# A change to a kernel

A Trainium2 kernel in Tile for eight cores. Each change is traced through the code before it is run; then its result is given, and at the end why.

## The inputs

From the reference program:

~~~python
kernel_name = 'mk_seq_preln_d1_jaxref_r8_a8774b'
~~~

The reference program's inputs, by name, type and shape, before any split over the cores:

~~~text
L0_attn_x: bfloat16 [16, 512, 128]
L0_attn_delta: bfloat16 [128, 16, 1]
L0_attn_alpha: bfloat16 [128, 16, 1]
L0_attn_beta: bfloat16 [128, 16, 1]
L0_attn_gamma: bfloat16 [128, 16]
L0_attn_omega: bfloat16 [128]
L0_ffn_wqkv: bfloat16 [2, 128, 1536]
L0_ffn_q_scale: bfloat16 [2, 64]
L0_ffn_k_scale: bfloat16 [2, 64]
L0_ffn_wo: bfloat16 [2, 512, 128]
L0_ffn_ln_g: bfloat16 [2, 128]
L0_ffn_ln_b: bfloat16 [2, 128]
L0_ffn_w1: bfloat16 [2, 128, 682]
L0_ffn_b1: bfloat16 [2, 682]
L0_ffn_w2: bfloat16 [2, 341, 128]
L0_ffn_b2: bfloat16 [2, 128]
~~~

## The kernel

This version passes the check below.

~~~python
import numpy as np
import ml_dtypes
import concourse.bass as bass
from concourse import mybir
F = mybir.dt.float32
B = mybir.dt.bfloat16
ACT = mybir.ActivationFunctionType
ALU = mybir.AluOpType
AX = mybir.AxisListType
NEG = -1.0e30
def input_shard_spec():
    return {"L0_attn_x": (("core_a", "core_b", "hbm"), None, None)}
def _consts():
    p = np.arange(128)
    c = {}
    eye = np.eye(128, dtype=np.float32)
    c["ident"] = eye
    c["cmat"] = eye - 1.0 / 128
    c["oned"] = np.full((128, 128), 1.0 / 128, np.float32)
    R = np.zeros((128, 128), np.float32)
    for h in range(2):
        for d in range(32):
            R[h * 64 + d, h * 64 + d + 32] = -1.0
            R[h * 64 + d + 32, h * 64 + d] = 1.0
    c["rott"] = R.T.copy()
    ssel = np.zeros((128, 8, 32), np.float32)
    for k in range(8):
        ssel[:64, k, 2 * k] = 1
        ssel[64:, k, 2 * k + 1] = 1
    c["ssel"] = ssel.reshape(128, -1)
    q = np.arange(64)
    key = np.arange(128)
    m = np.where((key[None, :] - 64 > q[:, None]) | (key[None, :] < q[:, None]), NEG, 0.0)
    m0 = np.where(key[None, :] < 64, NEG, m)
    c["masks"] = np.concatenate([m, m], 0)
    c["masks0"] = np.concatenate([m0, m], 0)
    mtv = np.zeros((128, 10, 128), np.float32)
    for v in range(10):
        w, pr = (v // 2, v % 2) if v < 8 else (0, v - 8)
        mtv[:64, v] = m if v < 8 else m0
        mtv[64 + 8 * w + 4 * pr:64 + 8 * w + 4 * pr + 4, v] = 1
    c["mtv"] = mtv.reshape(128, -1)
    rr0 = np.zeros((128, 8, 64), np.float32)
    rr0[:64] = np.eye(64)[:, None, :]
    rr0 = rr0.reshape(128, 4, 128)
    for r in range(32):
        rr0[64 + r, r % 4] = 1
    c["rr0"] = rr0.reshape(128, -1)
    half = np.arange(0, 64, 2, dtype=np.float64)
    inv = 1.0 / 10000.0 ** (half / 64)
    t = np.arange(1024, dtype=np.float64)[:512]
    fr = inv[:, None] * t[None, :]
    base = (half + 0.4 * 64) / (1.4 * 64)
    sc = base[:, None] ** ((t[None, :] - 256) / 32.0)
    rep = lambda a: np.concatenate([a] * 4, 0)
    tabs = [np.cos(fr) * sc * 8, np.sin(fr) * sc * 8, np.cos(fr) / sc, np.sin(fr) / sc]
    c["tabs"] = np.stack([rep(a) for a in tabs], 1).reshape(128, -1)
    small = {}
    small["maskdl"] = (p[:, None] % 16 == np.arange(16)[None, :]).astype(np.float32)
    small["msel"] = (p[:, None] // 16 == np.arange(8)[None, :]).astype(np.float32)
    jj = np.arange(8)[None, :] - (p // 16)[:, None]
    small["djj"] = np.maximum(jj, 0).astype(np.float32)
    small["mjj"] = (jj >= 0).astype(np.float32)
    small["ejj"] = (jj == 0).astype(np.float32)
    small["jp1"] = np.tile(np.arange(1, 9), (128, 1)).astype(np.float32)
    small["j7"] = (7 - p // 16)[:, None].astype(np.float32)
    small["l20"] = np.full((128, 1), 20 * np.log(2.0), np.float32)
    small["eps"] = np.full((128, 1), 1e-5, np.float32)
    sel = np.zeros((128, 8, 128), np.float32)
    for g in range(8):
        for x in range(128):
            sel[16 * g + x % 16, g, x] = 1
    small["sel"] = sel.reshape(128, -1)
    return c, small
def _pack(d, dtype):
    off, parts, o = {}, [], 0
    for k, v in d.items():
        off[k] = (o, v.shape[1])
        parts.append(v)
        o += v.shape[1]
    return off, np.concatenate(parts, 1).astype(dtype)
def kernel(tc, ins, outs):
    nc = tc.nc
    V, A, G, T = nc.vector, nc.scalar, nc.gpsimd, nc.tensor
    with (
        tc.sbuf_pool(name="const", bufs=1) as cp,
        tc.psum_pool(name="ps", bufs=1) as pp,
        nc.allow_low_precision(reason="bf16 activations"),
    ):
        _body(tc, nc, V, A, G, T, cp, pp, ins, outs)
def _body(tc, nc, V, A, G, T, cp, pp, ins, outs):
    emx = tc.sbuf_pool(name="ema", bufs=1)
    wk = emx.__enter__()
    cb, cs = _consts()
    boff, bdat = _pack(cb, ml_dtypes.bfloat16)
    soff, sdat = _pack(cs, np.float32)
    bdram = nc.inline_tensor(bdat, name="cbf")
    sdram = nc.inline_tensor(sdat, name="cf32")
    def one(dt=F, n=512):
        return pp.tile([128, n], dt, tag="one", bufs=3, name="one")
    def two():
        return pp.tile([128, 2, 512], F, tag="two", bufs=2, name="two")
    xt = wk.tile([128, 8, 128], B, name="xt")
    nc.sync.dma_start(out=xt[:], in_=ins["L0_attn_x"][:, :, :].rearrange("b (c j) d -> (b c) j d", j=8))
    par = cp.tile([128, 65], B, name="par")
    for i, nm in enumerate(["delta", "alpha", "beta"]):
        nc.scalar.dma_start(out=par[:, 16 * i:16 * i + 16], in_=ins["L0_attn_" + nm][:, :, :].rearrange("d n o -> d (n o)"))
    nc.scalar.dma_start(out=par[:, 48:64], in_=ins["L0_attn_gamma"][:, :])
    nc.scalar.dma_start(out=par[:, 64:65], in_=ins["L0_attn_omega"][:].unsqueeze(1))
    sm = cp.tile([128, sdat.shape[1]], F, name="sm")
    nc.sync.dma_start(out=sm[:], in_=sdram[:, :])
    cbt = cp.tile([128, bdat.shape[1]], B, name="cbt")
    nc.sync.dma_start(out=cbt[:], in_=bdram[:, :])
    def CB(k):
        o, n = boff[k]
        return cbt[:, o:o + n]
    def CS(k):
        o, n = soff[k]
        return sm[:, o:o + n]
    ident = CB("ident")
    wqkv, wo, w1, w2, cols, b1row, b2bc = [], [], [], [], [], [], []
    for l in range(2):
        t = cp.tile([128, 1536], B, name=f"wqkv{l}")
        nc.sync.dma_start(out=t[:], in_=ins["L0_ffn_wqkv"][l, :, :])
        wqkv.append(t)
        t = cp.tile([128, 4, 128], B, name=f"wo{l}")
        nc.sync.dma_start(out=t[:], in_=ins["L0_ffn_wo"][l, :, :].rearrange("(k p) d -> p k d", p=128))
        wo.append(t)
        t = cp.tile([128, 682], B, name=f"w1{l}")
        nc.sync.dma_start(out=t[:], in_=ins["L0_ffn_w1"][l, :, :])
        w1.append(t)
        t = cp.tile([128, 3, 128], B, name=f"w2{l}")
        nc.sync.dma_start(out=t[:, 0:2, :], in_=ins["L0_ffn_w2"][l, 0:256, :].rearrange("(k p) d -> p k d", p=128))
        nc.sync.dma_start(out=t[0:85, 2, :], in_=ins["L0_ffn_w2"][l, 256:341, :])
        w2.append(t)
        t = cp.tile([128, 11], B, name=f"cols{l}")
        V.memset(t[:], 0.0)
        for h in range(2):
            nc.gpsimd.dma_start(out=t[64 * h:64 * h + 64, 0:1], in_=ins["L0_ffn_q_scale"][l, :].unsqueeze(1))
            nc.gpsimd.dma_start(out=t[64 * h:64 * h + 64, 1:2], in_=ins["L0_ffn_k_scale"][l, :].unsqueeze(1))
        nc.gpsimd.dma_start(out=t[:, 2:3], in_=ins["L0_ffn_ln_g"][l, :].unsqueeze(1))
        nc.gpsimd.dma_start(out=t[:, 3:4], in_=ins["L0_ffn_ln_b"][l, :].unsqueeze(1))
        nc.gpsimd.dma_start(out=t[:, 4:5], in_=ins["L0_ffn_b2"][l, :].unsqueeze(1))
        for ag in range(2):
            for k in range(3):
                n = 128 if k < 2 else 85
                o = 341 * ag + 128 * k
                nc.gpsimd.dma_start(out=t[0:n, 5 + 3 * ag + k:6 + 3 * ag + k], in_=ins["L0_ffn_b1"][l, o:o + n].unsqueeze(1))
        cols.append(t)
    b2b = cp.tile([128, 128], B, name="b2b")
    nc.gpsimd.dma_start(out=b2b[:], in_=ins["L0_ffn_b2"][1:2, :].broadcast_to([128, 128]))
    Rr = []
    for b in range(2):
        t = cp.tile([96, 512], B, name=f"Rr{b}")
        G.tensor_copy(t[0:64, :], CB("rr0")[0:64, :])
        Rr.append(t)
    parf = wk.tile([128, 65], F, name="parf")
    sg = wk.tile([128, 32], F, name="sg")
    A.activation(sg[:], par[:, 0:32], ACT.Sigmoid)
    A.preload_act_table_set("natural_log_exp_and_others")
    V.tensor_copy(parf[:], par[:])
    rh = wk.tile([128, 33], F, name="rh")
    qt = wk.tile([128, 16], F, name="qt")
    V.tensor_tensor(qt[:], sg[:, 0:16], sg[:, 16:32], op=ALU.mult)
    V.tensor_scalar(qt[:], qt[:], -1.0, 1.0, op0=ALU.mult, op1=ALU.add)
    A.activation(rh[:, 0:16], qt[:], ACT.Ln)
    V.tensor_tensor(rh[:, 16:32], parf[:, 32:48], parf[:, 48:64], op=ALU.mult)
    V.scalar_tensor_tensor(rh[:, 16:32], rh[:, 16:32], 0.25, sg[:, 0:16], op0=ALU.mult, op1=ALU.mult)
    V.tensor_copy(rh[:, 32:33], parf[:, 64:65])
    gp = one()
    gp3 = gp[:].rearrange("p (g n) -> p g n", g=8)
    for g in range(8):
        T.matmul(gp3[:, g, 0:33], CS("sel")[:, 128 * g:128 * g + 128], rh[:], start=True, stop=True)
    gs = wk.tile([128, 8, 33], F, name="gs")
    V.tensor_copy(gs[:], gp3[:, :, 0:33])
    lqr, cr, omr = gs[:, :, 0:16], gs[:, :, 16:32], gs[:, :, 32:33]
    mdl = CS("maskdl")
    e1 = wk.tile([128, 8, 16], F, name="e1")
    A.activation(e1[:], lqr, ACT.Exp, scale=CS("j7"))
    W1 = wk.tile([128, 128, 16], B, name="W1")
    V.tensor_tensor(W1[:], e1[:].rearrange("p g n -> p (g n)").unsqueeze(2).broadcast_to([128, 128, 16]),
                    mdl.unsqueeze(1).broadcast_to([128, 128, 16]), op=ALU.mult)
    selt = wk.tile([128, 2, 16, 8], F, name="selt")
    lcs = wk.tile([128, 2, 16], F, name="lcs")
    for i, src in enumerate([lqr, cr]):
        for nh in range(2):
            V.tensor_tensor(selt[:, i, nh::2, :], src[:, :, nh * 8:nh * 8 + 8], CS("msel").unsqueeze(1).broadcast_to([128, 8, 8]), op=ALU.mult)
    V.reduce_sum(lcs[:].rearrange("p a b -> p (a b)"), selt[:].rearrange("p a b c -> p (a b) c"), axis=AX.X)
    q8 = wk.tile([128, 16], F, name="q8")
    A.activation(q8[:], lcs[:, 0, :], ACT.Exp, scale=8.0)
    D0 = wk.tile([128, 16, 2, 64], F, name="D0")
    A.activation(D0[:].rearrange("p g b c -> p g (b c)"), q8[:].unsqueeze(2).broadcast_to([128, 16, 128]), ACT.Copy)
    G.memset(D0[:, :, :, 0:1], 0.0)
    e2 = wk.tile([128, 16, 8], F, name="e2")
    V.tensor_tensor(e2[:], lcs[:, 0, :].unsqueeze(2).broadcast_to([128, 16, 8]), CS("jp1").unsqueeze(1).broadcast_to([128, 16, 8]), op=ALU.mult)
    A.activation(e2[:], e2[:], ACT.Exp)
    V.tensor_tensor(e2[:], e2[:], lcs[:, 1, :].unsqueeze(2).broadcast_to([128, 16, 8]), op=ALU.mult)
    W2 = wk.tile([128, 16, 8, 16], B, name="W2")
    G.tensor_tensor(W2[:].rearrange("p a j d -> p (a j) d"), e2[:].rearrange("p a j -> p (a j)").unsqueeze(2).broadcast_to([128, 128, 16]),
                    mdl.unsqueeze(1).broadcast_to([128, 128, 16]), op=ALU.mult)
    k3a = wk.tile([128, 8, 8, 16], F, name="k3a")
    V.tensor_tensor(k3a[:], lqr.unsqueeze(2).broadcast_to([128, 8, 8, 16]),
                    CS("djj").unsqueeze(1).unsqueeze(3).broadcast_to([128, 8, 8, 16]), op=ALU.mult)
    A.activation(k3a[:], k3a[:], ACT.Exp)
    V.tensor_tensor(k3a[:], k3a[:], cr.unsqueeze(2).broadcast_to([128, 8, 8, 16]), op=ALU.mult)
    k3 = wk.tile([128, 8, 8], F, name="k3")
    V.reduce_sum(k3[:].rearrange("p g j -> p (g j)"), k3a[:].rearrange("p g j n -> p (g j) n"), axis=AX.X)
    V.tensor_tensor(k3[:], k3[:], CS("mjj").unsqueeze(1).broadcast_to([128, 8, 8]), op=ALU.mult)
    omt = wk.tile([128, 8, 8], F, name="omt")
    V.tensor_tensor(omt[:], omr.broadcast_to([128, 8, 8]), CS("ejj").unsqueeze(1).broadcast_to([128, 8, 8]), op=ALU.mult)
    V.tensor_tensor(k3[:], k3[:], omt[:], op=ALU.add)
    W3 = wk.tile([128, 8, 8, 16], B, name="W3")
    V.tensor_tensor(W3[:].rearrange("p g j d -> p (g j) d"), k3[:].rearrange("p g j -> p (g j)").unsqueeze(2).broadcast_to([128, 64, 16]),
                    mdl.unsqueeze(1).broadcast_to([128, 64, 16]), op=ALU.mult)
    def ln_tok(src, dst, tag):
        st = wk.tile([128, 8, 6], F, name="st" + tag)
        mv = wk.tile([128, 8, 2], F, name="mv" + tag)
        rs = wk.tile([128, 8], F, name="rs" + tag)
        for j in range(8):
            V.bn_stats(st[:, j, :], src[:, j, :])
        for j in range(8):
            V.bn_aggr(mv[:, j, :], st[:, j, :])
        A.activation(rs[:], mv[:, :, 1], ACT.Ln, bias=CS("eps"))
        A.activation(rs[:], rs[:], ACT.Exp, scale=-0.5)
        for j in range(8):
            V.tensor_scalar(dst[:, j, :], src[:, j, :], mv[:, j, 0:1], rs[:, j:j + 1], op0=ALU.subtract, op1=ALU.mult)
    xn = wk.tile([128, 8, 128], B, name="xn")
    ln_tok(xt, xn, "a")
    xnj = wk.tile([128, 8, 8, 16], B, name="xnj")
    V.tensor_copy(xnj[:], xn[:].rearrange("p j (g d) -> p g j d", g=8))
    ups = one(B, 1024)
    for g in range(8):
        T.transpose(ups[:, 128 * g:128 * g + 128], xnj[:, g, :, :].rearrange("p j d -> p (j d)"), ident)
    U = wk.tile([128, 8, 128], B, name="U")
    V.tensor_copy(U[:].rearrange("p g c -> p (g c)"), ups[:])
    H = wk.tile([128, 2056], B, name="H")
    V.memset(H[:, 0:1], 0.0)
    for half in range(2):
        sp = two()
        for i in range(8):
            gn = half * 8 + i
            T.matmul(sp[:, i // 4, (i % 4) * 128:(i % 4) * 128 + 128], W1[:, gn * 8:gn * 8 + 8, :].rearrange("p n d -> p (n d)"), U[:, gn // 2, :], start=True, stop=True)
        V.tensor_tensor_scan(H[:, 1 + half * 1024:1 + half * 1024 + 1024], D0[:].rearrange("p g b c -> p (g b c)")[:, half * 1024:half * 1024 + 1024],
                             sp[:].rearrange("p a b -> p (a b)"), 0.0, op0=ALU.mult, op1=ALU.add)
    V.memset(H[:, 0:2048].rearrange("p (a c) -> p a c", c=64)[:, :, 0:1], 0.0)
    yp = two()
    for g in range(8):
        o = yp[:, g // 4, (g % 4) * 128:(g % 4) * 128 + 128]
        T.matmul(o, U[:, g, :], W3[:, g, :, :].rearrange("p j d -> p (j d)"), start=True, stop=False)
        for nh in range(2):
            gn = 2 * g + nh
            T.matmul(o, H[:, gn * 128:gn * 128 + 128], W2[:, gn, :, :].rearrange("p j d -> p (j d)"), start=False, stop=nh == 1)
    x1 = cp.tile([128, 8, 128], F, name="x1")
    for hf in range(2):
        V.tensor_tensor(x1[:].rearrange("p j (g d) -> p g j d", g=8)[:, 4 * hf:4 * hf + 4],
                        yp[:, hf, :].rearrange("p (g j d) -> p g j d", g=4, j=8),
                        xt[:].rearrange("p j (g d) -> p g j d", g=8)[:, 4 * hf:4 * hf + 4], op=ALU.add)
    x2 = wk.tile([128, 8, 128], B, name="x2")
    ln_tok(x1, x2, "b")
    x1b = cp.tile([128, 8, 128], F, name="x1b")
    G.tensor_tensor(x1b[:], x1[:], b2b[:].unsqueeze(1).broadcast_to([128, 8, 128]), op=ALU.add)
    xps = one(B, 1024)
    for j in range(8):
        T.transpose(xps[:, 128 * j:128 * j + 128], x2[:, j, :], ident)
    X = cp.tile([128, 1024], F, name="X")
    A.activation(X[:].rearrange("p (c j) -> p j c", j=8), xps[:].rearrange("p (j c) -> p j c", j=8), ACT.Copy)
    emx.__exit__(None, None, None)
    wkx = tc.sbuf_pool(name="work", bufs=1, reuse_waits="tile")
    wk = wkx.__enter__()
    colf, tabs, w1f, b1f = [], [], [], []
    for l in range(2):
        cf = cp.tile([128, 11], F, name=f"cf{l}")
        V.tensor_copy(cf[:], cols[l][:])
        tb = cp.tile([128, 4, 512], B, name=f"tb{l}")
        for i in range(4):
            V.tensor_scalar_mul(tb[:, i, :], CB("tabs")[:, 512 * i:512 * i + 512], cf[:, i // 2:i // 2 + 1])
        wf = cp.tile([128, 682], B, name=f"w1f{l}")
        V.tensor_scalar_mul(wf[:], w1[l][:], cf[:, 2:3])
        bp = one()
        for ag in range(2):
            for k in range(3):
                n = 128 if k < 2 else 85
                o = 341 * ag + 128 * k
                T.matmul(bp[0:n, 3 * ag + k:3 * ag + k + 1], w1[l][:, o:o + n], cols[l][:, 3:4], start=True, stop=True)
        bf = cp.tile([128, 6], F, name=f"b1f{l}")
        V.memset(bf[:], 0.0)
        for (lo, hi, c0, c1) in [(0, 128, 0, 2), (0, 128, 3, 5), (0, 85, 2, 3), (0, 85, 5, 6)]:
            V.tensor_tensor(bf[lo:hi, c0:c1], bp[lo:hi, c0:c1], cf[lo:hi, 5 + c0:5 + c1], op=ALU.add)
        colf.append(cf); tabs.append(tb); w1f.append(wf); b1f.append(bf)
    VA, VB, KF = [], [], []
    for b in range(2):
        va = cp.tile([128, 4, 8, 65], B, name=f"VA{b}")
        vb = cp.tile([128, 4, 8, 65], B, name=f"VB{b}")
        kf = cp.tile([128, 4, 576], B, name=f"KF{b}")
        G.memset(va[:, :, :, 64:65], 1.0)
        G.memset(vb[0:64, 0, :, :], 0.0)
        G.memset(kf[:, :, 0:64], 0.0)
        VA.append(va); VB.append(vb); KF.append(kf)
    osb = cp.tile([128, 1024], B, name="osb")
    ssp = pp.tile([128, 512], F, tag="ssp", bufs=1, name="ssp")
    HA, HF = [], []
    for b in range(2):
        for lst, nm in ((HA, "ha"), (HF, "hf")):
            t = wk.tile([128, 512], B, name=f"{nm}{b}")
            G.memset(t[64:128, 0:1], 0.0)
            lst.append(t)
    def shift_in(b, h):
        xb = X[:, 512 * b:512 * b + 512]
        V.tensor_copy(h[0:64, :], xb[0:64, :])
        A.activation(h[64:128, 1:512], xb[64:128, 0:511], ACT.Copy)
    def attn(l, b):
        h = HA[b]
        shift_in(b, h)
        va, vb, kf, rr = VA[b], VB[b], KF[b], Rr[b]
        tb = tabs[l]
        rab = wk.tile([128, 16, 512], B, name=f"rab{b}")
        ra, rb = rab[:, 0:8, :], rab[:, 8:16, :]
        sqs = {}
        so = 64 * b
        yield 0.6
        def ss(k):
            T.matmul(ssp[so:so + 32, :], CB("ssel")[:, 32 * k:32 * k + 32], sqs[k][:], start=k == 0, stop=k == 7, tile_position=(0, so))
        def vproj(i):
            vp = one()
            T.matmul(vp[:], h[:, 128 * i:128 * i + 128], wqkv[l][:, 1024:1536], start=True, stop=True)
            A.activation(va[:, i, :, 0:64], vp[:].rearrange("p (h d) -> p h d", h=8), ACT.Copy)
        for k in range(8):
            qp = one()
            qc = wk.tile([128, 512], B, name=f"qc{b}", bufs=3)
            T.matmul(qp[:], wqkv[l][:, 128 * k:128 * k + 128], h[:], start=True, stop=True)
            A.activation(qc[:], qp[:], ACT.Copy)
            sq = sqs[k] = wk.tile([128, 512], B, name=f"sq{b}", bufs=5)
            if k in (2, 5, 7):
                V.tensor_tensor(sq[:], qc[:], qc[:], op=ALU.mult)
            else:
                G.tensor_tensor(sq[:], qc[:], qc[:], op=ALU.mult)
            i = 2 * (k // 4)
            V.tensor_tensor(ra[:, k, :], qc[:], tb[:, i, :], op=ALU.mult)
            V.tensor_tensor(rb[:, k, :], qc[:], tb[:, i + 1, :], op=ALU.mult)
            if k >= 3:
                ss(k - 3)
            yield 1.0
        for k in range(5, 8):
            ss(k)
        ssm = wk.tile([128, 512], F, name=f"ssm{b}")
        V.tensor_scalar_max(ssm[0:16, :], ssp[so:so + 16, :], 1e-24)
        A.activation(ssm[0:16, :], ssm[0:16, :], ACT.Ln, scale=2.0**40)
        rn = wk.tile([128, 512], B, name=f"rn{b}")
        A.activation(rn[0:16, :], ssm[0:16, :], ACT.Exp, scale=-0.5, bias=CS("l20")[0:16, :])
        rnb = wk.tile([128, 8, 512], B, name=f"rnb{b}")
        rd = tc.dram_tile([16, 512], B, name=f"rd{l}{b}")
        nc.sync.dma_start(out=rd[:], in_=rn[0:16, :])
        for hf in range(2):
            for pr in range(2):
                nc.sync.dma_start(out=rnb[64 * pr:64 * pr + 64, 4 * hf:4 * hf + 4, :],
                                  in_=rd[8 * hf + pr:8 * hf + 8:2, :].unsqueeze(0).broadcast_to([64, 4, 512]))
        yield 1.0
        for i in range(4):
            vproj(i)
            yield 0.6
        nc.sync.dma_start(out=vb[64:128, :, :, :], in_=va[0:64, :, :, :])
        nc.sync.dma_start(out=vb[0:64, 1:4, :, :], in_=va[64:128, 0:3, :, :])
        qf = wk.tile([128, 4, 512], B, name=f"qf{b}")
        yield 3.0
        for k in range(8):
            rp = one()
            T.matmul(rp[:], ident, ra[:, k, :], start=True, stop=False)
            T.matmul(rp[:], CB("rott"), rb[:, k, :], start=False, stop=True)
            dst = qf[:, k, :] if k < 4 else kf[:, k - 4, 64:576]
            V.tensor_tensor(dst, rp[:], rnb[:, k, :], op=ALU.mult)
            yield 0.7
        mx = wk.tile([128, 4, 8], F, name=f"mx{b}")
        for w in range(4):
            s = two()
            for pr in range(2):
                T.matmul(s[:, pr, :], ident, CB("masks0" if w == 0 else "masks").unsqueeze(1).broadcast_to([128, 4, 128]), start=True, stop=True)
            for k in range(4):
                for w2 in range(2):
                    for pr in range(2):
                        t0 = 64 * (2 * w + w2)
                        T.matmul(s[64 * w2:64 * w2 + 64, pr, 128 * k:128 * k + 128], qf[64 * pr:64 * pr + 64, k, t0:t0 + 64],
                                 kf[64 * pr:64 * pr + 64, k, t0:t0 + 128], start=False, stop=True, skip_group_check=True)
            V.reduce_max(mx[:, w, :], s[:].rearrange("p a (b c) -> p (a b) c", c=128), axis=AX.X)
            yield 1.2
        mxb = wk.tile([128, 32], B, name=f"mxb{b}")
        V.tensor_scalar_mul(mxb[:], mx[:].rearrange("p a b -> p (a b)"), -1.0)
        mp = one()
        T.matmul(mp[64:96, 0:128], mxb[:], ident, start=True, stop=True, tile_position=(0, 64))
        V.tensor_tensor(rr[64:96, :].rearrange("p (k f) -> p k f", k=4), mp[64:96, 0:128].unsqueeze(1).broadcast_to([32, 4, 128]),
                        CB("rr0")[64:96, :].rearrange("p (k f) -> p k f", k=4), op=ALU.mult)
        yield 1.5
        oT = wk.tile([128, 4, 512], B, name=f"oT{b}")
        pts, obs = [None] * 4, [None] * 4
        def sT(w):
            s = two()
            for pr in range(2):
                mt = lambda v: CB("mtv")[0:96, 128 * v:128 * v + 128]
                if w == 0:
                    for w2 in range(2):
                        T.matmul(s[:, pr, :].rearrange("p (k w q) -> p k w q", k=4, w=2)[:, :, w2, :], mt(8 + pr if w2 == 0 else pr),
                                 rr[:].rearrange("p (k w q) -> p k w q", k=4, w=2)[:, :, w2, :], start=w2 == 0, stop=True, skip_group_check=True)
                else:
                    T.matmul(s[:, pr, :], mt(2 * w + pr), rr[:], start=True, stop=True)
            for k in range(4):
                for w2 in range(2):
                    for pr in range(2):
                        t0 = 64 * (2 * w + w2)
                        o = (2 * k + w2) * 64
                        T.matmul(s[:, pr, o:o + 64], kf[64 * pr:64 * pr + 64, k, t0:t0 + 128],
                                 qf[64 * pr:64 * pr + 64, k, t0:t0 + 64], start=False, stop=True, skip_group_check=True)
            pt = wk.tile([128, 2, 4, 2, 64], B, name=f"pt{b}", bufs=2)
            A.activation(pt[:].rearrange("p a k w q -> p (a k w q)"), s[:].rearrange("p a b -> p (a b)"), ACT.Exp)
            pts[w] = pt
        def av_(w):
            pt = pts[w]
            av = two()
            for pr in range(2):
                for k in range(4):
                    for w2 in range(2):
                        vv = va if w2 == 1 else vb
                        T.matmul(av[64 * w2:64 * w2 + 64, pr, 65 * k:65 * k + 65], pt[:, pr, k, w2, :], vv[:, w, 2 * k + pr, :], start=True, stop=True)
            av4 = av[:, :, 0:260].rearrange("p a (k d) -> p a k d", d=65)
            rc = wk.tile([128, 2, 4, 1], F, name=f"rc{b}", bufs=2)
            V.reciprocal(rc[:], av4[:, :, :, 64:65])
            ob = wk.tile([128, 4, 2, 64], B, name=f"ob{b}", bufs=2)
            V.tensor_tensor(ob[:].rearrange("p k a d -> p a k d"), av4[:, :, :, 0:64], rc[:].broadcast_to([128, 2, 4, 64]), op=ALU.mult)
            obs[w] = ob
        def ot_(w):
            tp = one(B, 1024)
            for k in range(4):
                T.transpose(tp[:, 128 * k:128 * k + 128], obs[w][:, k, :, :].rearrange("p a d -> p (a d)"), ident)
            A.activation(oT[:, :, 128 * w:128 * w + 128], tp[:, 0:512].rearrange("p (k t) -> p k t", k=4), ACT.Copy)
        for w in range(6):
            if w < 4:
                sT(w)
            if 1 <= w < 5:
                av_(w - 1)
            if w >= 2:
                ot_(w - 2)
            yield 1.6
        wop = one()
        for k in range(4):
            T.matmul(wop[:], wo[l][:, k, :], oT[:, k, :], start=k == 0, stop=k == 3)
        xb = X[:, 512 * b:512 * b + 512]
        V.tensor_tensor(xb, wop[:], xb, op=ALU.add)
        yield 1.5
    def ffn(l, b):
        h = HF[b]
        shift_in(b, h)
        yield 1.0
        xc = one()
        T.matmul(xc[:], CB("cmat"), h[:], start=True, stop=True)
        xcs = wk.tile([128, 512], B, name=f"xcs{b}")
        V.tensor_copy(xcs[:], xc[:])
        sq = wk.tile([128, 512], B, name=f"fsq{b}")
        A.activation(sq[:], xc[:], ACT.Square)
        yield 1.0
        vp = one()
        T.matmul(vp[:], CB("oned"), sq[:], start=True, stop=True)
        lv = wk.tile([128, 512], F, name=f"flv{b}")
        A.activation(lv[:], vp[:], ACT.Ln, bias=CS("eps"))
        rs = wk.tile([128, 512], B, name=f"frs{b}")
        A.activation(rs[:], lv[:], ACT.Exp, scale=-0.5)
        yield 1.5
        hn = wk.tile([128, 512], B, name=f"fhn{b}")
        V.tensor_tensor(hn[:], xcs[:], rs[:], op=ALU.mult)
        gt = wk.tile([128, 3, 512], B, name=f"gt{b}")
        ge = wk.tile([128, 3, 512], B, name=f"ge{b}")
        yield 0.5
        for k in range(3):
            n = 128 if k < 2 else 85
            gp_ = one()
            T.matmul(gp_[0:n, :], w1f[l][:, 341 + 128 * k:341 + 128 * k + n], hn[:], start=True, stop=True)
            A.activation(ge[0:n, k, :], gp_[0:n, :], ACT.Gelu, bias=b1f[l][0:n, 3 + k:4 + k])
        if not (l == 1 and b == 1):
            A.preload_act_table_set("natural_log_exp_and_others")
        yield 2.5
        for k in range(3):
            n = 128 if k < 2 else 85
            ap_ = one()
            T.matmul(ap_[0:n, :], w1f[l][:, 128 * k:128 * k + n], hn[:], start=True, stop=True)
            V.scalar_tensor_tensor(gt[0:n, k, :], ap_[0:n, :], b1f[l][0:n, k:k + 1], ge[0:n, k, :], op0=ALU.add, op1=ALU.mult)
            yield 0.7
        xb = X[:, 512 * b:512 * b + 512]
        if l == 0:
            op = one()
            for k in range(3):
                n = 128 if k < 2 else 85
                T.matmul(op[:], w2[l][0:n, k, :], gt[0:n, k, :], start=k == 0, stop=k == 2)
            V.scalar_tensor_tensor(xb, op[:], colf[l][:, 4:5], xb, op0=ALU.add, op1=ALU.add)
        else:
            xc_ = wk.tile([128, 512], B, name=f"xcb{b}")
            G.tensor_copy(xc_[:], xb)
            op = two()
            for j in range(8):
                o = op[64 * b:64 * b + 64, j // 4, (j % 4) * 128:(j % 4) * 128 + 128]
                T.matmul(o, xc_[:, j::8], ident, start=True, stop=False)
                for k in range(3):
                    n = 128 if k < 2 else 85
                    T.matmul(o, gt[0:n, k, j::8], w2[l][0:n, k, :], start=False, stop=k == 2)
            V.tensor_tensor(osb[64 * b:64 * b + 64, :], op[64 * b:64 * b + 64, :, :].rearrange("p a b -> p (a b)"),
                            x1b[64 * b:64 * b + 64, :, :].rearrange("p j d -> p (j d)"), op=ALU.add)
        yield 1.0
    def stream(b):
        for l in range(2):
            yield from attn(l, b)
            yield from ffn(l, b)
    g = [stream(0), stream(1)]
    vt = [0.0, 14.0]
    for x in g[0]:
        vt[0] += x
        while vt[1] < vt[0]:
            vt[1] += next(g[1])
    every = wk.tile([128, 16, 512], B, name="rab0")[:].rearrange("p (r h) f -> p r (h f)", h=2)
    ccx = tc.collective(replica_groups=[list(range(8))], shared_outs=[every], sems=2)
    cc = ccx.__enter__()
    cc.remote_dma_broadcast_einops(every[0:64, :, :], osb[0:64, :], remote_sem=cc.sems[0], repeat="R p f -> S p R f")
    for x in g[1]:
        pass
    cc.remote_dma_broadcast_einops(every[64:128, :, :], osb[64:128, :], remote_sem=cc.sems[1], repeat="R p f -> S p R f")
    o = outs[0][:, :, :].rearrange("(r b) (c j) d -> b c r (j d)", b=2, j=8)
    for b in range(2):
        cc.wait_inc(cc.sems[b], 16, acquire=[every[64 * b:64 * b + 64, :, :]])
    ccx.__exit__(None, None, None)
    for b in range(2):
        for r in range(4):
            (nc.sync if r % 2 else nc.scalar).dma_start(out=o[b, :, 2 * r:2 * r + 2, :], in_=every[64 * b:64 * b + 64, 2 * r:2 * r + 2, :])
    wkx.__exit__(None, None, None)
~~~

## The check

Each version is built for the chip and then run in the instruction-level simulator with its race detector on. The run must end, and the outputs must be finite and agree with the reference within bounds. A version can fail by a data race, a semaphore race, a deadlock, NaN or inf, wrong values, a read of memory that it has not written, or a refusal by the build. The simulator fills memory that was never written with NaN and refuses most reads of bytes that still belong to an earlier tile. Tile gives a tile its slot at its first write; tiles of one tag take their slots in the order in which the code first writes them, while other ready work may be reordered; a deadlock over slots is found when the kernel is built.

## Change 1, to the kernel above

~~~diff
--- before.py
+++ after.py
@@ -316,10 +316,23 @@
         rab = wk.tile([128, 16, 512], B, name=f"rab{b}")
         ra, rb = rab[:, 0:8, :], rab[:, 8:16, :]
         sqs = {}
-        so = 64 * b
+        rnb = wk.tile([128, 8, 512], B, name=f"rnb{b}")
         yield 0.6
         def ss(k):
-            T.matmul(ssp[so:so + 32, :], CB("ssel")[:, 32 * k:32 * k + 32], sqs[k][:], start=k == 0, stop=k == 7, tile_position=(0, so))
+            so = 64 * b + 32 * (k // 4)
+            T.matmul(ssp[so:so + 32, :], CB("ssel")[:, 32 * (k % 4):32 * (k % 4) + 32], sqs[k][:], start=k % 4 == 0, stop=k % 4 == 3, tile_position=(0, so))
+        def rnorm(hf):
+            so = 64 * b + 32 * hf
+            ssm = wk.tile([8, 512], F, name=f"ssm{b}", bufs=2)
+            V.tensor_scalar_max(ssm[:], ssp[so:so + 8, :], 1e-24)
+            A.activation(ssm[:], ssm[:], ACT.Ln, scale=2.0**40)
+            rn = wk.tile([8, 512], B, name=f"rn{b}", bufs=2)
+            A.activation(rn[:], ssm[:], ACT.Exp, scale=-0.5, bias=CS("l20")[0:8, :])
+            rd = tc.dram_tile([8, 512], B, name=f"rd{l}{b}{hf}")
+            nc.sync.dma_start(out=rd[:], in_=rn[:])
+            for pr in range(2):
+                nc.sync.dma_start(out=rnb[64 * pr:64 * pr + 64, 4 * hf:4 * hf + 4, :],
+                                  in_=rd[pr:8:2, :].unsqueeze(0).broadcast_to([64, 4, 512]))
         def vproj(i):
             vp = one()
             T.matmul(vp[:], h[:, 128 * i:128 * i + 128], wqkv[l][:, 1024:1536], start=True, stop=True)
@@ -330,38 +343,29 @@
             T.matmul(qp[:], wqkv[l][:, 128 * k:128 * k + 128], h[:], start=True, stop=True)
             A.activation(qc[:], qp[:], ACT.Copy)
             sq = sqs[k] = wk.tile([128, 512], B, name=f"sq{b}", bufs=5)
-            if k in (2, 5, 7):
+            if k in (2, 4, 6, 7):
                 V.tensor_tensor(sq[:], qc[:], qc[:], op=ALU.mult)
             else:
                 G.tensor_tensor(sq[:], qc[:], qc[:], op=ALU.mult)
             i = 2 * (k // 4)
             V.tensor_tensor(ra[:, k, :], qc[:], tb[:, i, :], op=ALU.mult)
             V.tensor_tensor(rb[:, k, :], qc[:], tb[:, i + 1, :], op=ALU.mult)
-            if k >= 3:
-                ss(k - 3)
+            if k >= 2:
+                ss(k - 2)
+            if k == 5:
+                rnorm(0)
             yield 1.0
-        for k in range(5, 8):
-            ss(k)
-        ssm = wk.tile([128, 512], F, name=f"ssm{b}")
-        V.tensor_scalar_max(ssm[0:16, :], ssp[so:so + 16, :], 1e-24)
-        A.activation(ssm[0:16, :], ssm[0:16, :], ACT.Ln, scale=2.0**40)
-        rn = wk.tile([128, 512], B, name=f"rn{b}")
-        A.activation(rn[0:16, :], ssm[0:16, :], ACT.Exp, scale=-0.5, bias=CS("l20")[0:16, :])
-        rnb = wk.tile([128, 8, 512], B, name=f"rnb{b}")
-        rd = tc.dram_tile([16, 512], B, name=f"rd{l}{b}")
-        nc.sync.dma_start(out=rd[:], in_=rn[0:16, :])
-        for hf in range(2):
-            for pr in range(2):
-                nc.sync.dma_start(out=rnb[64 * pr:64 * pr + 64, 4 * hf:4 * hf + 4, :],
-                                  in_=rd[8 * hf + pr:8 * hf + 8:2, :].unsqueeze(0).broadcast_to([64, 4, 512]))
+        vproj(0)
+        ss(6)
+        ss(7)
+        rnorm(1)
         yield 1.0
-        for i in range(4):
+        for i in range(1, 4):
             vproj(i)
             yield 0.6
         nc.sync.dma_start(out=vb[64:128, :, :, :], in_=va[0:64, :, :, :])
         nc.sync.dma_start(out=vb[0:64, 1:4, :, :], in_=va[64:128, 0:3, :, :])
         qf = wk.tile([128, 4, 512], B, name=f"qf{b}")
-        yield 3.0
         for k in range(8):
             rp = one()
             T.matmul(rp[:], ident, ra[:, k, :], start=True, stop=False)
@@ -506,7 +510,7 @@
             yield from attn(l, b)
             yield from ffn(l, b)
     g = [stream(0), stream(1)]
-    vt = [0.0, 14.0]
+    vt = [0.0, 9.0]
     for x in g[0]:
         vt[0] += x
         while vt[1] < vt[0]:
~~~

### Trace

1. The hunks, in order.
 - `attn` head: `so = 64 * b` is dropped and `rnb` is created before the first yield.
 - `ss(k)` now writes quadrant `64 * b + 32 * (k // 4)` of `ssp`, using `ssel` block `k % 4`, with a group of four matmuls per half.
 - New `rnorm(hf)`: `ssm` [8,512] F with `bufs=2`, `rn` [8,512] B with `bufs=2`, a DRAM tile `rd{l}{b}{hf}`, and one store plus two broadcast loads into `rnb`.
 - Loop over k: squares 2, 4, 6, 7 go on VectorE; `ss` lags by 2; `rnorm(0)` comes at k = 5.
 - Tail: `vproj(0)`, `ss(6)`, `ss(7)`, `rnorm(1)`; the old [128,512] `ssm` and `rn` with one buffer each go; `yield 3.0` goes.
 - `vt = [0.0, 9.0]`.

2. Selector and groups. `ssel[:64, k, 2 * k] = 1` and `ssel[64:, k, 2 * k + 1] = 1`, so block `k % 4` fills rows 0 to 7 of the quadrant. For k = 0 it gives rows 0 and 1, for k = 3 rows 6 and 7, for k = 4 block 0 again in the next quadrant. `start` holds at k = 0 and 4, `stop` at 3 and 7. Could `start` at k = 4 erase the first half? Its output is partitions 32..63 (b = 0) or 96..127 (b = 1). The Trainium skill's PSUM page limits the clear to the bank and the quadrants written, so quadrants 0 and 2 keep their bits. Each output has M = 32, exactly one quadrant.

3. Is column position 96 legal? The operand has K = 128 at row 0 and `tile_position=(0, so)` equals the output's start partition: 0, 32, 64 or 96. The Trainium skill's TensorE page allows all four. All these matmuls share a row tile, so different column tiles may write one bank.

4. Timing of reads in the loop. k = 2 issues `ss(0)`, k = 5 issues `ss(3)` and then `rnorm(0)`, k = 6 `ss(4)`, k = 7 `ss(5)`, and the tail issues 6 and 7 before `rnorm(1)`. Each read of eight rows follows its `stop`. While `V.tensor_scalar_max(ssm[:], ssp[so:so + 8, :], 1e-24)` reads, TensorE may want `ss(4)` in the same bank. Both go through the one tile `ssp`, and dependencies within a tensor are kept by bank, so Tile orders the pair.

5. `rnorm` operands. The read starts at 0, 32, 64 or 96 with eight partitions; the write starts at 0. There is one PSUM input. The Ln is in place; the Exp takes `CS("l20")[0:8, :]`, matching eight partitions. The store reads all of `rn`, which the Exp wrote whole. `rd[pr:8:2, :]` has rows pr, pr+2, pr+4, pr+6, which is 2·kk + pr for kk = 0..3, placed at `rnb[:, 4 * hf + kk]`. The old row was 8·hf + 2·kk + pr, the same head. Each half is a separate DRAM tile, so its loads follow its own store. All eight `rnb` planes are filled on both 64-partition halves before `rnb[:, k, :]` is read.

6. Slots. `sq` has five slots and is read two trips later, so trip 5 finds the slot of trip 0 already consumed by `ss(0)`. `rnb` is first written in `rnorm(0)`; its layer-0 readers precede that by a whole ffn. `vproj(0)` takes a `one` tile and its ScalarE copy frees it in the same step. No `one` or `two` tile is held across a yield, so the new interleaving closes no slot cycle.

7. Stream offset. Stream 1 is advanced until its clock reaches stream 0's total T, so it consumes about T − 9, never past its end, and `next(g[1])` does not run out. Its ffn sums to 1.0 + 1.0 + 1.5 + 0.5 + 2.5 + 2.1 + 1.0 = 9.6, so what remains for the collective's region lies inside `ffn(1, 1)`. `every` takes the tag `rab0` after stream 0 has traced all its uses of it. `osb[64:128]` is still written before its broadcast.

8. Does the space hold? `ssm` goes from 2048 to 2 × 2048 bytes per partition, `rn` from 1024 to 2 × 1024. Only eight partitions are used, but the tile's bytes are reserved on every partition. Growth per stream is 3072, for both 6144 bytes. The total must be formed.

9. The `const` pool, bytes per partition:
 - `par` 130, `sm` 1083 × 4 = 4332, `cbt` 4864 × 2 = 9728: 14190.
 - `wqkv` 6144, `wo` 2048, `w1` 2728, `w2` 1536, `cols` padded 64, `b2b` 256, `Rr` 2048: 14824, running 29014.
 - `x1`, `x1b`, `X` 3 × 4096 = 12288: 41302.
 - `cf` 88, `tb` 8192, `w1f` 2728, `b1f` 48: 52358.
 - `VA` and `VB` 4 × 4160 = 16640, `KF` 9216, `osb` 2048: 80262.

10. The `work` pool per stream, after the change:
 - `ha`, `hf` 2048; `rab` 16384; `qc` 3072; `sq` 5120: 26624.
 - `ssm` 4096; `rn` 2048; `rnb` 8192; `qf` 4096: 45056.
 - `mx` 128, `mxb` 64, `oT` 4096, `pt` 4096, `rc` 64, `ob` 2048: 55552.
 - `xcs` 1024, `fsq` 1024, `flv` 2048, `frs` 1024, `fhn` 1024, `gt` 3072, `ge` 3072, `xcb` 1024: 68864.
 - Two streams: 137728. `every` shares `rab0` and adds nothing.

11. Sum: 80262 + 137728 = 217990 bytes. The Trainium skill's SBUF page gives 224 KiB less 16 KiB of descriptor scratch, about 208 KiB, which is 212992 bytes. The sum is 4998 bytes over. Before the change it was 217990 − 6144 = 211846, which fits with 1146 bytes left, so the total agrees with a passing base. Rounding tiles to 32 bytes adds about 150 bytes and changes neither side. The `ema` pool is closed before `work` opens, so it does not enter this peak, and its release cannot help either.

12. Weighing. The selector, quadrants, DRAM rows and ordering all close. The one finding is capacity: the second buffers of `ssm` and `rn` push the two pools past the usable SBUF by about 5 KB. It would be met when the pools are placed, before any instruction runs. The remaining doubt is whether the builder's usable size is exactly 208 KiB and whether every tag keeps its own slots. The forecast is a refusal by the build for lack of space.

Verdict before the run: the build refuses it (chance of passing: 27 in 100).

### Result

The version was refused by the build.

~~~text
ValueError: Not enough space for pool "work" with 134.5 kb per partition, max_allocated=0 in MemoryType.SB. There was 129.3125 kb per partition left
Pool allocated at kernel.py:296
~~~

## Trying a fix

Steps 8 to 11 found this fault. The 134.5 kb of pool "work" is step 10's 137728 bytes; the 129.3125 kb left is 132416. The overrun is 5312 bytes, and `bufs=2` on `ssm` and `rn` added 6144. Dropping only one of the two second buffers would not suffice.

~~~diff
--- before.py
+++ after.py
@@ -324,8 +324,8 @@
         def rnorm(hf):
             so = 64 * b + 32 * hf
-            ssm = wk.tile([8, 512], F, name=f"ssm{b}", bufs=2)
+            ssm = wk.tile([8, 512], F, name=f"ssm{b}")
             V.tensor_scalar_max(ssm[:], ssp[so:so + 8, :], 1e-24)
             A.activation(ssm[:], ssm[:], ACT.Ln, scale=2.0**40)
-            rn = wk.tile([8, 512], B, name=f"rn{b}", bufs=2)
+            rn = wk.tile([8, 512], B, name=f"rn{b}")
             A.activation(rn[:], ssm[:], ACT.Exp, scale=-0.5, bias=CS("l20")[0:8, :])
             rd = tc.dram_tile([8, 512], B, name=f"rd{l}{b}{hf}")
~~~

The pool falls to 131584 bytes, 128.5 kb, under 129.3125 kb with 832 bytes to spare. With one slot each, `rnorm(1)` waits for the first half's Exp and for its store to `rd`; both come earlier and need nothing from the second half, so no slot cycle arises. The split of `ssp` by quadrant and the new offset 9.0 have not yet run and carry the remaining risk. Chance of passing: 90 in 100.

The patched version passed the check.

The run confirms that the patched version builds and passes the simulator's check; it was not run on a chip. Together the edits cure the fault for the check. Neither was run alone, so that both are needed stays arithmetic. The patch gives up the change's second buffers, so the second half's `ssm` and `rn` writes wait for the first half's readers. The quadrant split and the offset 9.0 stay.

## Why change 1 failed

The rule that decides the case comes from the message: a pool must fit in what the pools still open leave on each partition. By the language's SBUF allocation rule, a tile's free-dimension bytes are reserved on all partitions, so going from `[128, 512]` to `[8, 512]` saves nothing. Before the change `ssm` and `rn` had one buffer each, and `work` took 131584 bytes, inside the 132416 left.

On a chip. The build refuses this version, so no program exists and nothing reaches a chip.

The trace in hindsight. The forecast was right, by the right cause. Steps 8 to 11 decided it, and step 10's total equals the message's pool size exactly, which bears out that each tag keeps its own slots.

Two figures of step 11 do not match the builder's: "4998 bytes over" is 5312, and "1146 bytes left" before the change is 832. Both are 314 bytes off. Padding to 32 bytes explains 154 of them, and the printed code does not account for the other 160 under the 208 KiB limit that the step assumed. The doubt about that limit is settled only as far as the room left for `work`. The patched version's pass fits that figure.

To carry over. When a change adds tiles or buffers in a nearly full SBUF, count the free-dimension bytes per buffer for every stream, ignoring how few partitions a tile uses, and compare the pool with what the other open pools leave.
